# A change to a kernel

A Trainium2 kernel in Tile. Each change is traced through the code before it is run; then its result is given, and at the end why.

## The inputs

From the reference program:

~~~python
kernel_name = 'mk_seq_postln_d1_jaxref_r8_310f0e'
~~~

The reference program's inputs, by name, type and shape:

~~~text
L0_attn_x: float32 [16, 512, 128]
L0_attn_Wq: float32 [128, 128]
L0_attn_Wk: float32 [128, 128]
L0_attn_Wv: float32 [128, 128]
L0_attn_Wo: float32 [128, 128]
L0_attn_G1: float32 [128, 8]
L0_attn_G2: float32 [8, 128]
L0_attn_gamma: float32 [128]
L0_attn_beta: float32 [128]
L0_attn_theta: float32 [16, 1, 8]
L0_ffn_router_w: float32 [8, 128]
L0_ffn_rg: float32 [8, 128, 512]
L0_ffn_ru: float32 [8, 128, 512]
L0_ffn_rd: float32 [8, 512, 128]
L0_ffn_sg: float32 [128, 1024]
L0_ffn_su: float32 [128, 1024]
L0_ffn_sd: float32 [1024, 128]
~~~

## The kernel

This version passes the check below. Parts that the changes do not touch are left out, as marked.

~~~python
import math
from contextlib import ExitStack
import concourse.bass as bass
import concourse.tile as tile
from concourse import mybir
from concourse.bass import ds, ts
from concourse.masks import make_identity
from concourse._compat import with_exitstack
F32 = mybir.dt.float32
I32 = mybir.dt.int32
AF = mybir.ActivationFunctionType
ALU = mybir.AluOpType
AX = mybir.AxisListType
PSUM = bass.MemoryType.PSUM
DRAM = bass.MemoryType.DRAM
ORDERED = {mybir.EngineType.PE, mybir.EngineType.Activation, mybir.EngineType.DVE, mybir.EngineType.Pool}
P = 128
B, N, D = 16, 512, 128
NC = N // P
T = B * N
NT = T // P
E, CAP, IR, IS = 8, 1280, 512, 1024
NS = CAP // P
NSLOT = E * CAP
# ... lines 25 to 29 left out
C1 = 102944.0 / 2 ** 14
C2 = 2.0 * math.pi - C1
MAGIC = 1.5 * 2.0 ** 23
PI_BELOW = 3.141592
HALF = P // 2
# ... lines 35 to 55 left out
):
    nc = tc.nc
    outv = out.rearrange("(t p) d -> p t d", p=P)
    keep = ctx.enter_context(tc.tile_pool(name="keep", bufs=1))
    dram = ctx.enter_context(tc.tile_pool(name="dram", bufs=1, space=DRAM))
    small = ctx.enter_context(tc.tile_pool(name="small", bufs=4))
    hp = ctx.enter_context(tc.tile_pool(name="hid", bufs=3))
# ... lines 63 to 65 left out
    ident = keep.tile([P, P], F32, name="ident")
# ... lines 67 to 73 left out
    base = x1T.rearrange("p (t d) -> p t d", d=D)
# ... lines 75 to 77 left out
    count = keep.tile([P, E], F32, name="count")
# ... lines 79 to 82 left out
    def ln_stats(src, mv, n):
        st = small.tile([P, n, 6], F32, tag="st", name="st")
# ... lines 85 to 96 left out
        nc.scalar.activation(root, var, AF.Sqrt, bias=eps_col)
# ... lines 98 to 100 left out
    def shared_steps(b):
# ... lines 102 to 104 left out
        half = IS // P // 2
        def gate_half(i):
            if i % half == 0:
                h[i // half] = hp.tile([P, half, N], F32, tag="h", name=f"h_{b}_{i}")
# ... lines 109 to 118 left out
        def up_half(i):
            pool, tag = home["u"]
            pu = pool.tile([P, N], F32, tag=tag, name=f"pu_{b}_{i}")
            nc.tensor.matmul(pu, su_sb[:, ts(i, P)], seq, start=True, stop=True)
            nc.vector.tensor_tensor(h[i // half][:, i % half, :], h.pop(("s", i)), pu, ALU.mult)
            latest[0] = h[i // half][:, i % half, 0:1]
        def down_half(c, k):
            if k == 0:
                pool, tag = home["d"]
                h["d"] = pool.tile([P, D], F32, tag=tag, name=f"pd_{b}_{c}")
            pd = h["d"]
            for i in range(k * half, k * half + half):
                nc.tensor.matmul(
                    pd, h[k][:, i - k * half, ts(c, P)], sd_sb[:, i, :], start=(i == 0), stop=(i == IS // P - 1)
                )
            if k == 1:
                t = b * NC + c
                nc.vector.tensor_tensor(base[:, t, :], pd, x1[:, t, 0:D], ALU.add)
                done.add(t)
# ... lines 138 to 147 left out
    latest = [None]
    UP_NS, DOWN_NS = 860, 890
    def shared_order(seqs):
        steps, behind = [], []
        for b in seqs:
            up, down = shared_steps(b)
            steps += up[:4] + behind + up[4:]
            behind = down
        return steps + behind
    feed = shared_order(range(B))
    groups = [(0, 6), (6, 12), (12, 16)]
    with ExitStack() as ph:
        cst = ph.enter_context(tc.tile_pool(name="cst", bufs=1))
        wk1 = ph.enter_context(tc.tile_pool(name="wk1", bufs=1))
# ... lines 162 to 171 stand in the diff
            xts[b] = xT = wk2.tile([P, NC, P + HALF], F32, tag="xT", name=f"xT_{b}")
            nc.sync.dma_start(xT, xt[b])
        def load_x(b):
            xs[b] = x_sb = xp.tile([P, NC, D], F32, tag="x_sb", name=f"x_{b}")
            nc.sync.dma_start(x_sb, x[b].rearrange("(c p) d -> p c d", p=P))
        ordered = ExitStack()
        ordered.enter_context(tc.manual_schedule(engines=ORDERED))
        if True:
            th_row = cst.tile([1, D + HALF], F32, name="th_row")
            nc.scalar.dma_start(th_row, theta.unsqueeze(0))
            W = cst.tile([P, 512], F32, name="W")
            nc.scalar.dma_start(W, wqkv)
            g1t_sb = cst.tile([8, D], F32, name="g1t_sb")
            nc.sync.dma_start(g1t_sb, g1t)
            g2_sb = cst.tile([8, D], F32, name="g2_sb")
            nc.sync.dma_start(g2_sb, g2)
            xts[0] = wk2.tile([P, NC, P + HALF], F32, tag="xT", name="xT_0")
            nc.sync.dma_start(xts[0][:, 0:1], xt[0, :, 0:1])
            nc.sync.dma_start(xts[0][:, 1:], xt[0, :, 1:])
            ones = cst.tile([P, P], F32, name="ones")
            nc.vector.memset(ones, 1.0)
            zcol = cst.tile([P, 1], F32, name="zcol")
            nc.vector.memset(zcol, 0.0)
            half_pi = cst.tile([P, 1], F32, name="half_pi")
            nc.vector.memset(half_pi, math.pi / 2)
            by_turn = cst.tile([1, P], F32, name="by_turn")
            nc.vector.memset(by_turn, 1.0 / (2.0 * math.pi))
            warm = cst.tile([P, 1], F32, name="warm")
            nc.scalar.activation(warm, half_pi, AF.Silu)
            load_x(0)
            wo_sb = cst.tile([P, D], F32, name="wo_sb")
            rw_sb = cst.tile([P, 32], F32, name="rw_sb")
            nc.vector.memset(rw_sb, 0.0)
            gam = cst.tile([P, D], F32, name="gam")
            bet = cst.tile([P, D], F32, name="bet")
            load_xT(1)
            nc.sync.dma_start(wo_sb, wo)
            nc.sync.dma_start(rw_sb[:, 0:E], router_t)
            nc.sync.dma_start(gam, gamma.partition_broadcast(P))
            nc.sync.dma_start(bet, beta.partition_broadcast(P))
            load_x(1)
            posi = cst.tile([P, NC], I32, name="posi")
            nc.gpsimd.iota(posi, pattern=[[P, NC]], base=0, channel_multiplier=1)
            pos = cst.tile([P, 2, NC], F32, name="pos")
            nc.vector.tensor_copy(pos[:, 0, :], posi)
            posj = cst.tile([P, NC], I32, name="posj")
            for at, of in ((0, HALF), (HALF, 0)):
                nc.gpsimd.iota(posj[at : at + HALF, :], pattern=[[P, NC]], base=of, channel_multiplier=1)
# ... lines 220 to 229 stand in the diff
            pth = ps_w.tile([P, M], F32, tag="w", name="pth")
            nc.tensor.matmul(pth, ones[0:1, :], th_row, start=True, stop=True)
            ptu = ps_w.tile([P, M], F32, tag="w", name="ptu")
            nc.tensor.matmul(ptu, by_turn, th_row, start=True, stop=True)
            pg = ps_w.tile([P, D], F32, tag="w", name="pg12")
            nc.tensor.matmul(pg, g1t_sb, g2_sb, start=True, stop=True)
            cst_tok = cst.tile([P, NC, 2, 16, 2, 8], F32, name="cst_tok")
            scratch = hp.tile([P, 10, M], F32, tag="h", name="scratch")
            turns_of = wk1.tile([P, M], F32, tag="o", name="turns_of")
            th_sb = wk1.tile([P, M], F32, tag="w", name="th_sb")
            both = (slice(0, D), 0), (slice(D, M), 1)
            def linear(c, th):
                for m, order in both:
# ... lines 243 to 285 stand in the diff
            bmask = cst.tile([P, 64], F32, name="bmask")
            nc.gpsimd.memset(bmask, 1.0)
            same_head = bmask.rearrange("p (a i u d) -> p a i u d", i=2, u=2, d=8)
            nc.gpsimd.affine_select(
                same_head, same_head, pattern=[[-64, 2], [-16, 2], [-32, 2], [0, 8]], compare_op=ALU.is_ge, fill=0.0,
                base=0, channel_multiplier=1,
            )
            nc.gpsimd.affine_select(
                same_head, same_head, pattern=[[64, 2], [16, 2], [32, 2], [0, 8]], compare_op=ALU.is_ge, fill=0.0,
                base=15, channel_multiplier=-1,
            )
            for at in (0, HALF):
                rows = causal[at : at + HALF, :]
# ... lines 299 to 305 stand in the diff
            startrow = cst.tile([P, E], F32, name="startrow")
            goes_on = {}
            for n in sorted({(b1 - b0) * NC for b0, b1 in groups}):
                goes_on[n] = cst.tile([P, E, n + 1], F32, name=f"goes_on{n}")
            tri = cst.tile([P, P], F32, name="tri")
            toki = cst.tile([P, NT], I32, name="toki")
# ... lines 312 to 321 stand in the diff
            nc.gpsimd.affine_select(
# ... lines 323 to 475 stand in the diff
            po = ps_w.tile([P, NC, D], F32, tag="w", name=f"po_{b}")
            for c in range(NC):
                nc.tensor.matmul(po[:, c, :], oT[:, ts(c, P)], wo_sb, start=True, stop=True)
            nc.gpsimd.tensor_tensor(x_sb, x_sb, bet.unsqueeze(1).to_broadcast([P, NC, D]), ALU.add)
            yield
            o = wk1.tile([P, NC, D], F32, tag="o", name=f"o_{b}")
            nc.vector.scalar_tensor_tensor(o, gate, 1.0, po, ALU.add, ALU.mult)
            yield
            mv = small.tile([P, NC, 2], F32, tag="mv", name="mv")
            ln_stats(o, mv, NC)
            r = rstd_of(mv[:, :, 1], NC, LN_EPS)
            yield
            w = wk1.tile([P, NC, D], F32, tag="w", name=f"w_{b}")
            nb1 = small.tile([P, NC], F32, tag="nb1", name="nb1")
            nc.vector.scalar_tensor_tensor(nb1, mv[:, :, 0], -1.0, r, ALU.mult, ALU.mult)
            for c in range(NC):
                nc.scalar.activation(
                    w[:, c, :], o[:, c, :], AF.Identity, bias=nb1[:, c : c + 1], scale=r[:, c : c + 1]
# ... lines 494 to 497 left out
            nc.vector.tensor_tensor(w, w, gam.unsqueeze(1).to_broadcast([P, NC, D]), ALU.mult)
            nc.vector.tensor_tensor(w, w, x_sb, ALU.add)
# ... lines 500 to 506 left out
            nc.vector.scalar_tensor_tensor(nb, mv2[:, :, 0], -1.0, r2, ALU.mult, ALU.mult)
            def normed_rows(*chunks):
                for c in chunks:
                    nc.scalar.activation(
                        x1[:, b * NC + c, 0:D], w[:, c, :], AF.Identity, bias=nb[:, c : c + 1], scale=r2[:, c : c + 1]
                    )
            normed_rows(0, 1)
            sq = small.tile([P, NC], F32, tag="sq", name="sq")
            nc.vector.tensor_tensor(sq, r2, r2, ALU.mult)
            nc.vector.tensor_tensor(sq, sq, mv2[:, :, 1], ALU.mult)
            nc.vector.tensor_scalar(sq, sq, RMS_EPS, None, ALU.add)
            nc.gpsimd.tensor_tensor(rms[:, mine], sq, neghalf[:, :NC], ALU.pow)
            yield
            normed_rows(2, 3)
            yield
            px1 = ps_w.tile([P, N], F32, tag="w", name=f"px1_{b}")
# ... lines 523 to 528 stand in the diff
                nc.tensor.matmul(
                    plg[32 * c : 32 * c + 32, :], rw_sb, x1T[:, ds(b * N + c * P, P)], start=True, stop=True
                )
            lg = wk1.tile([P, P], F32, tag="lg", name=f"lg_{b}")
            nc.scalar.copy(lg, plg)
            yield
            yield
            plt = ps_w.tile([P, NC, 32], F32, tag="w", name=f"plt_{b}")
            nc.tensor.transpose(plt.rearrange("p c e -> p (c e)"), lg, ident)
            nc.vector.tensor_copy(logits[:, mine, :], plt[:, :, 0:E])
            normed.add(b)
        def route(b0, b1):
            t0, n = b0 * NC, (b1 - b0) * NC
            mine = slice(t0, t0 + n)
            def wide(name):
                return rp.tile([P, n, E], F32, tag=name, name=f"{name}_{b0}")
            def narrow(name):
                return rp.tile([P, n], F32, tag=name, name=f"{name}_{b0}")
            def by_token(t):
                return t.unsqueeze(2).to_broadcast([P, n, E])
            def by_expert(t):
                return t.unsqueeze(1).to_broadcast([P, n, E])
            prob = wide("prob")
            nc.vector.tensor_tensor(prob, logits[:, mine, :], by_token(rms[:, mine]), ALU.mult)
            yield
            top = narrow("top")
# ... lines 555 to 557 left out
            yield "exp"
            nc.scalar.activation(prob, prob, AF.Exp)
            yield "wait"
            tot = narrow("tot")
            nc.vector.tensor_reduce(tot, prob, AX.X, ALU.add)
# ... lines 563 to 565 left out
            nc.vector.tensor_tensor(prob, prob, by_token(tot), ALU.mult)
            yield
            nc.vector.scalar_tensor_tensor(prob, prob, FLT_MIN, prob, ALU.is_ge, ALU.mult)
            yield
            tops = rp.tile([P, 2, n], F32, tag="tops", name=f"tops_{b0}")
            hots = rp.tile([P, 2, n, E], F32, tag="hots", name=f"hots_{b0}")
# ... lines 572 to 590 left out
            both = narrow("both")
# ... lines 592 to 599 left out
            yield "wait"
# ... lines 601 to 604 left out
            tots = rp.tile([P, E, n + 1], F32, tag="tots", name=f"tots_{b0}")
            nc.scalar.copy(tots[:, :, 1:], pin[:, 1].rearrange("p t e -> p e t"))
            inside = rp.tile([P, n, E], F32, tag="sel", name=f"inside_{b0}")
            nc.scalar.copy(inside, pin[:, 0])
            nc.vector.tensor_copy(tots[:, :, 0], count)
            yield
            sums = rp.tile([P, E, n + 1], F32, tag="sums", name=f"sums_{b0}")
            nc.vector.tensor_tensor_scan(
                sums.rearrange("p e t -> p (e t)"), goes_on[n].rearrange("p e t -> p (e t)"),
                tots.rearrange("p e t -> p (e t)"), 0.0, ALU.mult, ALU.add,
            )
            yield
            rank = rp.tile([P, n, E], F32, tag="prob", name=f"rank_{b0}")
            nc.vector.tensor_tensor(rank, sums[:, :, :n].rearrange("p e t -> p t e"), inside, ALU.add)
            nc.vector.tensor_copy(count, sums[:, :, n])
            yield
            nc.vector.tensor_tensor(tmp, rank, by_expert(startrow), ALU.add)
            yield
            nc.vector.scalar_tensor_tensor(tmp, rank, float(CAP), tmp, ALU.is_lt, ALU.mult)
            yield
            nc.vector.tensor_tensor(hots, hots, tmp.unsqueeze(1).to_broadcast([P, 2, n, E]), ALU.mult)
            yield
            slot = rp.tile([P, 2, n], F32, tag="slot", name=f"slot_{b0}")
            nc.vector.tensor_reduce(slot, hots, AX.X, ALU.add)
            yield
            nc.vector.tensor_scalar(idx[:, :, mine], slot, float(NSLOT), None, ALU.add)
            scatters.extend((k, t) for t in range(t0, t0 + n) for k in range(2))
        def scatter(k, t):
            i = nc.gpsimd.indirect_dma_start(
                out=xg_dram[:, :],
                out_offset=bass.IndirectOffsetOnAxis(ap=idx[:, k, t : t + 1], axis=0),
                in_=x1[:, t, :],
                in_offset=None,
                bounds_check=NSLOT - 1,
                oob_is_err=False,
            )
            tc.declare_no_dep(i.ins, group="scatter", reason="rows of different slots")
            tc.add_to_no_dep_group("scatter", i.ins)
        beat = cst.tile([P, 1], F32, name="beat")
        def scatter_behind(column=None):
            if scatters:
                if column is not None:
# ... lines 647 to 652 stand in the diff
        def advance(gens, slot=None):
            for g in list(gens):
                if told.get(id(g)) == slot:
                    told[id(g)] = next(g, gens)
# ... lines 657 to 671 stand in the diff
                g = todo[0][1]
                if told.get(id(g)) not in (None, slot):
                    return
                r = told[id(g)] = next(g, todo)
                if r is todo:
                    todo.pop(0)
                    del told[id(g)]
                if r is not None:
                    return
        def stopped(*what):
            if todo and told.get(id(todo[0][1])) in what:
                told[id(todo[0][1])] = None
# ... lines 684 to 779 stand in the diff
                    fill(fills.pop(0))
                t += 1
        ordered.close()
    with ExitStack() as ph:
        wp = ph.enter_context(tc.tile_pool(name="wexp", bufs=2))
        ep = ph.enter_context(tc.tile_pool(name="eio", bufs=2))
        esp = ph.enter_context(tc.tile_pool(name="esil", bufs=3))
        yp = ph.enter_context(tc.tile_pool(name="yrow", bufs=6))
        gp = ph.enter_context(tc.tile_pool(name="gath", bufs=3))
        fp = ph.enter_context(tc.tile_pool(name="fin", bufs=3))
        ps_g = ph.enter_context(tc.tile_pool(name="ps_g", bufs=3, space=PSUM))
        ps_d = ph.enter_context(tc.tile_pool(name="ps_d", bufs=2, space=PSUM))
# ... lines 792 to 794 left out
        def load_expert(e):
# ... lines 796 to 801 left out
            xg = wp.tile([P, NS, R], F32, tag="xg", name=f"xg_{e}")
            nc.sync.dma_start(xg, xg_dram[ts(e, CAP), :].rearrange("(c p) d -> p c d", p=P))
            got[e] = rg_sb, ru_sb, rd_sb, xg
        xgTs, targets, taken = {}, {}, {}
        def clear_rows(e, o0, n):
            if o0 == 0:
                taken[e] = ok = ep.tile([P, 2, NS], I32, tag="ok", name=f"ok_{e}")
                nc.vector.tensor_scalar(ok[:, 0], slotno, count[:, e : e + 1], -1.0, ALU.is_lt, ALU.mult)
                nc.vector.tensor_scalar(ok[:, 1], slotno, count[:, e : e + 1], float(NOBODY), ALU.is_ge, ALU.mult)
            here = slice(o0 // P, (o0 + n) // P)
            rows = got[e][3][:, here, :].bitcast(I32)
            nc.vector.tensor_tensor(
                rows, rows, taken[e][:, 0, here].unsqueeze(2).to_broadcast([P, n // P, R]), ALU.bitwise_and
            )
        def turn_rows(e, o0, n):
            if o0 == 0:
                xgTs[e] = ep.tile([P, CAP], F32, tag="xgT", name=f"xgT_{e}")
            xg = got[e][3]
            pt = ps_d.tile([P, N], F32, tag="d", name=f"ept_{e}_{o0}")
# ... lines 821 to 823 left out
        def targets_of(e):
            xg = got[e][3]
            mine = float(E - e)
            second = ep.tile([P, NS], F32, tag="second", name=f"second_{e}")
            nc.vector.tensor_scalar(second, xg[:, :, D + 1], mine, None, ALU.not_equal)
            to = ep.tile([P, NS], I32, tag="to", name=f"to_{e}")
# ... lines 830 to 836 left out
        def back(e, h, o0, c):
            to, wt = targets[e]
            at = o0 // P + c
# ... lines 840 to 861 left out
        def add_up(b):
            for k in range(2):
                t0 = b * NC
                m = sum(t in done for t in range(t0, t0 + NC))
                for to, c0, c1 in ((base[:, :, :], 0, m), (x1[:, :, 0:D], m, NC)):
                    if c0 < c1:
                        rows = to[:, t0 + c0 : t0 + c1, :]
# ... lines 869 to 875 left out
        def finish_lot(lot):
# ... lines 877 to 885 left out
            at = begun
# ... lines 887 to 890 left out
            at = begun
# ... lines 892 to 903 left out
        with tc.manual_schedule(engines=ORDERED):
# ... lines 905 to 919 left out
            for e in range(E):
                rg_sb, ru_sb, rd_sb, _ = got[e]
# ... lines 922 to 952 left out
            while feed or ends:
                if feed:
                    _, _, f = feed.pop(0)
# ... lines 956 to 976 left out
def kernel(**inputs):
# ... lines 978 to 987 left out
    first = _np.concatenate([a["Wq"].reshape(D, 16, 8), no_gate, kv[:, :, 0].reshape(D, 16, 8)], axis=2)
# ... lines 989 to 1017 left out
~~~

## The check

Each version is built for the chip and then run in the instruction-level simulator with its race detector on. The run must end, and the outputs must be finite and agree with the reference within bounds. A version can fail by a data race, a semaphore race, a deadlock, NaN or inf, wrong values, a read of memory that it has not written, or a refusal by the build. The simulator fills memory that was never written with NaN and refuses most reads of bytes that still belong to an earlier tile. Tile gives a tile its slot at its first write; tiles of one tag take their slots in the order in which the code first writes them, while other ready work may be reordered; a deadlock over slots is found when the kernel is built.

## Change 1, to the kernel above

~~~diff
--- before.py
+++ after.py
@@ -162,10 +162,10 @@
         wk2 = ph.enter_context(tc.tile_pool(name="wk2", bufs=2))
         wk3 = ph.enter_context(tc.tile_pool(name="wk3", bufs=3))
         xp = ph.enter_context(tc.tile_pool(name="xp", bufs=4))
-        etp = ph.enter_context(tc.tile_pool(name="etp", bufs=8))
+        etp = ph.enter_context(tc.tile_pool(name="etp", bufs=4))
         rp = ph.enter_context(tc.tile_pool(name="route", bufs=1))
-        ps_e = ph.enter_context(tc.tile_pool(name="ps_e", bufs=4, space=PSUM))
-        ps_w = ph.enter_context(tc.tile_pool(name="ps_w", bufs=4, space=PSUM))
+        ps_q = ph.enter_context(tc.tile_pool(name="ps_q", bufs=1, space=PSUM))
+        ps_w = ph.enter_context(tc.tile_pool(name="ps_w", bufs=6, space=PSUM))
         home.update(g=(ps_w, "w"), u=(ps_w, "w"), d=(ps_w, "w"))
         xs, xts = {}, {}
         def load_xT(b):
@@ -220,10 +220,8 @@
             nc.vector.tensor_copy(pos[:, 1, :], posj)
             rowi = cst.tile([P, 1], I32, name="rowi")
             nc.gpsimd.iota(rowi, pattern=[[0, 1]], base=0, channel_multiplier=1)
-            NVP = 4
-            vpads = [cst.tile([P, 8, 2, 40], F32, name=f"vpad{i}") for i in range(NVP)]
-            for vp in vpads[:2]:
-                nc.gpsimd.memset(vp, 0.0)
+            vpads = [cst.tile([P, 2, 8, 2, 40], F32, name=f"vpad{i}") for i in range(2)]
+            nc.gpsimd.memset(vpads[0], 0.0)
             def nought(tile_, n):
                 nc.scalar.copy(tile_, zcol.to_broadcast([P, n]))
             M = D + HALF
@@ -243,43 +241,57 @@
                     nc.scalar.activation(
                         scratch[:, NC + c, m], th[:, m], AF.Copy, scale=pos[:, order, c : c + 1]
                     )
-            linear(0, pth)
-            linear(1, pth)
+            for c in range(2):
+                linear(c, pth)
             nc.scalar.copy(
                 W[:, 0:384].rearrange("p (h n) -> p h n", n=24)[:, :, 8:16], pg.rearrange("p (h d) -> p h d", d=8)
             )
             nc.scalar.copy(th_sb, pth)
-        def angles(c, turns):
-            a, k = scratch[:, c], scratch[:, 8 + c % 2]
-            for m, order in both:
-                nc.vector.tensor_scalar(a[:, m], turns[:, m], pos[:, order, c : c + 1], MAGIC, ALU.mult, ALU.add)
+            for c in range(2, NC):
+                linear(c, th_sb)
+        def angles(q, turns):
+            two = slice(2 * q, 2 * q + 2)
+            a, k = scratch[:, two], scratch[:, 8:10]
+            for c in range(2):
+                for m, order in both:
+                    nc.vector.tensor_scalar(
+                        a[:, c, m], turns[:, m], pos[:, order, 2 * q + c : 2 * q + c + 1], MAGIC, ALU.mult, ALU.add
+                    )
+            yield
             nc.vector.tensor_scalar(k, a, MAGIC, None, ALU.subtract)
-            nc.vector.scalar_tensor_tensor(a, k, -C1, scratch[:, NC + c], ALU.mult, ALU.add)
+            yield
+            nc.vector.scalar_tensor_tensor(
+                a, k, -C1, scratch[:, NC + 2 * q : NC + 2 * q + 2], ALU.mult, ALU.add
+            )
+            yield
             nc.vector.scalar_tensor_tensor(a, k, -C2, a, ALU.mult, ALU.add)
             nc.vector.tensor_scalar(k, a, -PI_BELOW, PI_BELOW, ALU.max, ALU.min)
+            yield
         def by_twos(heads):
             return heads.rearrange("p (a u i) s d -> p a u i s d", u=2, i=2)
-        def sines(c):
-            nc.scalar.activation(scratch[:, NC + c], scratch[:, c], AF.Abs)
-            for s, (from_, scale, bias) in enumerate(
-                [(scratch[:, NC + c], -1.0, half_pi), (scratch[:, 8 + c % 2], 1.0, 0.0)]
-            ):
+        def sines(q):
+            two = slice(2 * q, 2 * q + 2)
+            sizes = scratch[:, NC + 2 * q : NC + 2 * q + 2]
+            nc.scalar.activation(sizes, scratch[:, two], AF.Abs)
+            for s, (from_, scale, bias) in enumerate([(sizes, -1.0, half_pi), (scratch[:, 8:10], 1.0, 0.0)]):
                 nc.scalar.activation(
-                    cst_tok[:, c, 0, :, s, :], from_[:, 0:D].rearrange("p (h d) -> p h d", d=8), AF.Sin,
+                    cst_tok[:, two, 0, :, s, :], from_[:, :, 0:D].rearrange("p c (h d) -> p c h d", d=8), AF.Sin,
                     scale=scale, bias=bias,
                 )
-                nc.scalar.activation(
-                    by_twos(cst_tok[:, c, 1])[:, :, 1, :, s, :],
-                    from_[:, D:].rearrange("p (a i d) -> p a i d", i=2, d=8), AF.Sin, scale=scale, bias=bias,
-                )
-        def same(c):
-            to, of = (by_twos(cst_tok[:, c, a])[:, :, 0].rearrange("p a i s d -> p a (i s d)") for a in (1, 0))
-            nc.vector.tensor_copy(to, of)
+                for c in range(2):
+                    nc.scalar.activation(
+                        by_twos(cst_tok[:, 2 * q + c, 1])[:, :, 1, :, s, :],
+                        from_[:, c, D:].rearrange("p (a i d) -> p a i d", i=2, d=8), AF.Sin, scale=scale, bias=bias,
+                    )
+        def same(q):
+            for c in range(2 * q, 2 * q + 2):
+                to, of = (by_twos(cst_tok[:, c, a])[:, :, 0].rearrange("p a i s d -> p a (i s d)") for a in (1, 0))
+                nc.vector.tensor_copy(to, of)
         if True:
             causal = cst.tile([P, HALF], F32, name="causal")
-            angles(0, ptu)
+            for _ in angles(0, ptu):
+                pass
             nc.vector.tensor_copy(turns_of, ptu)
-            angles(1, turns_of)
             par = cst.tile([P, 2], F32, name="par")
             nc.gpsimd.tensor_tensor(causal[:, 0:1], scratch[:, 8, 0:1], zcol, ALU.mult)
             nc.gpsimd.memset(causal, 1.0)
@@ -299,7 +311,7 @@
                 nc.gpsimd.affine_select(
                     rows, rows, pattern=[[1, HALF]], compare_op=ALU.is_ge, fill=0.0, base=0, channel_multiplier=-1
                 )
-            nc.gpsimd.memset(vpads[2], 0.0)
+            nc.gpsimd.memset(vpads[1], 0.0)
             expi = cst.tile([P, E], I32, name="expi")
             expf = cst.tile([P, E], F32, name="expf")
             first = cst.tile([P, E], F32, name="first")
@@ -312,10 +324,6 @@
             sloti = cst.tile([P, NS], I32, name="sloti")
         def constants_of_routing():
             nc.gpsimd.iota(expi, pattern=[[1, E]], base=0, channel_multiplier=0)
-            nc.vector.tensor_copy(expf, expi)
-            nc.vector.tensor_scalar(first, expf, -1.0, float(E), ALU.mult, ALU.add)
-            nc.vector.tensor_scalar(startrow, expf, float(CAP), float(-NSLOT), ALU.mult, ALU.add)
-            nc.vector.memset(count, 0.0)
             for g in goes_on.values():
                 nc.gpsimd.memset(g, 1.0)
                 nc.gpsimd.memset(g[:, :, 0], 0.0)
@@ -323,153 +331,171 @@
                 tri, ones, pattern=[[1, P]], compare_op=ALU.is_gt, fill=0.0, base=0, channel_multiplier=-1
             )
             nc.gpsimd.iota(toki, pattern=[[P, NT]], base=0, channel_multiplier=1)
+            nc.gpsimd.iota(sloti, pattern=[[P, NS]], base=0, channel_multiplier=1)
+        def constants_as_numbers():
+            nc.vector.tensor_copy(expf, expi)
+            nc.vector.tensor_scalar(first, expf, -1.0, float(E), ALU.mult, ALU.add)
+            nc.vector.tensor_scalar(startrow, expf, float(CAP), float(-NSLOT), ALU.mult, ALU.add)
+            nc.vector.memset(count, 0.0)
             nc.vector.tensor_copy(x1[:, :, D], toki)
-            nc.gpsimd.iota(sloti, pattern=[[P, NS]], base=0, channel_multiplier=1)
             nc.vector.tensor_copy(slotno, sloti)
-        def beginning_done(t):
-            if t == 2:
-                constants_of_routing()
         y_rows = y_dram.rearrange("(p q r s) d -> q p r (s d)", p=P, r=2, s=N // D)
         def fill(i):
             nc.sync.dma_start(y_rows[i], zero.unsqueeze(1).to_broadcast([P, 2, N]))
         fills = list(range(2 * T * D // (P * 2 * N)))
-        hats, qkt, ets, mids, lasts, gates, oTs = {}, {}, {}, {}, {}, {}, {}
-        def project(t):
-            products(t)
-            squash(t)
-            gate(t)
-            spread(t)
-            if t == NC - 1:
-                sines(t)
-            turn(t)
+        hats, qkt, ets, states, gates, oTs = {}, {}, {}, {}, {}, {}
+        NP = NT // 2
+        both_chunks = slice(0, 2)
         pqs, qks = {}, {}
-        def products(t):
-            b, c = divmod(t, NC)
-            pqs[t] = pq = ps_w.tile([P, 16, 32], F32, tag="w", name=f"pq_{t}")
-            nc.tensor.matmul(
-                pq[:, :, 0:24], xts[b][:, c, 0:P], W[:, 0:384].rearrange("p (h n) -> p h n", n=24), start=True, stop=True
-            )
-            nc.tensor.matmul(
-                pq[:, :, 24:32], xts[b][:, c, HALF:], W[:, 384:].rearrange("p (h n) -> p h n", n=8), start=True, stop=True
-            )
-        def squash(t):
-            pq = pqs[t]
-            qks[t] = qk = wk2.tile([P, 2 * D], F32, tag="qk", name=f"qk_{t}")
-            nc.scalar.activation(qk[:, 0:D].rearrange("p (h d) -> p h d", d=8), pq[:, :, 0:8], AF.Silu)
+        def products(p):
+            b, q = divmod(p, 2)
+            pqs[p] = pq = ps_q.tile([P, 2, 16, 32], F32, tag="q", name=f"pq_{p}")
+            for c in range(2):
+                xT = xts[b][:, 2 * q + c]
+                nc.tensor.matmul(
+                    pq[:, c, :, 0:24], xT[:, 0:P], W[:, 0:384].rearrange("p (h n) -> p h n", n=24), start=True, stop=True
+                )
+                nc.tensor.matmul(
+                    pq[:, c, :, 24:32], xT[:, HALF:], W[:, 384:].rearrange("p (h n) -> p h n", n=8), start=True, stop=True
+                )
+        def squash(p, chunks=both_chunks):
+            pq = pqs[p][:, chunks]
+            if p not in qks:
+                qks[p] = wk1.tile([P, 2, 2 * D], F32, tag="qk", name=f"qk_{p}")
+            qk = qks[p][:, chunks]
+            nc.scalar.activation(qk[:, :, 0:D].rearrange("p c (h d) -> p c h d", d=8), pq[:, :, :, 0:8], AF.Silu)
             for u in range(2):
                 nc.scalar.activation(
-                    qk[:, D:].rearrange("p (a u i d) -> p a u i d", u=2, i=2, d=8)[:, :, u],
-                    pq[:, 0:8, 16 + 8 * u : 24 + 8 * u].rearrange("p (a i) d -> p a i d", i=2), AF.Silu,
+                    qk[:, :, D:].rearrange("p c (a u i d) -> p c a u i d", u=2, i=2, d=8)[:, :, :, u],
+                    pq[:, :, 0:8, 16 + 8 * u : 24 + 8 * u].rearrange("p c (a i) d -> p c a i d", i=2), AF.Silu,
                 )
-        def gate(t):
-            b, c = divmod(t, NC)
-            pq = pqs[t]
-            if c == 0:
+        def gate(p):
+            b, q = divmod(p, 2)
+            if q == 0:
                 gates[b] = wk2.tile([P, NC, D], F32, tag="gate", name=f"gate_{b}")
             nc.scalar.activation(
-                gates[b][:, c, :].rearrange("p (h d) -> p h d", d=8), pq[:, :, 8:16], AF.Tanh, scale=0.5
-            )
-        def spread(t):
-            pq = pqs[t]
-            vp, v = vpads[t % NVP], pq[:, 8:16, 16:32].rearrange("p k (u d) -> p k u d", u=2)
+                gates[b][:, 2 * q : 2 * q + 2, :].rearrange("p c (h d) -> p c h d", d=8), pqs[p][:, :, :, 8:16],
+                AF.Tanh, scale=0.5,
+            )
+        def spread(p):
+            vp, v = vpads[p % 2], pqs.pop(p)[:, :, 8:16, 16:32].rearrange("p c k (u d) -> p c k u d", u=2)
             for half in range(2):
                 mine = slice(HALF * half, HALF * half + HALF)
                 for u in range(2):
-                    nc.scalar.copy(vp[mine, :, half ^ u, 8 * u : 8 * u + 8], v[mine, :, u, :])
-        def turn(t):
-            c, qk = t % NC, qks.pop(t)
-            if t < NC:
-                same(t)
-            hats[t] = hat = wk2.tile([P, 2, 2 * D], F32, tag="hat", name=f"hat_{t}")
+                    nc.scalar.copy(vp[mine, :, :, half ^ u, 8 * u : 8 * u + 8], v[mine, :, :, u, :])
+        def turn(p, chunks=both_chunks):
+            q = p % 2
+            if p not in hats:
+                hats[p] = wk2.tile([P, 2, 2, 2 * D], F32, tag="hat", name=f"hat_{p}")
+            mine = slice(2 * q + chunks.start, 2 * q + chunks.stop)
             nc.vector.tensor_tensor(
-                hat.rearrange("p a (h s d) -> p (a h) s d", s=2, d=8),
-                qk.rearrange("p (h d) -> p h d", d=8).unsqueeze(2).to_broadcast([P, 32, 2, 8]),
-                cst_tok[:, c].rearrange("p a h s d -> p (a h) s d"),
+                hats[p][:, chunks].rearrange("p c a (h s d) -> p (c a h) s d", s=2, d=8),
+                qks[p][:, chunks].rearrange("p c (h d) -> p (c h) d", d=8).unsqueeze(2).to_broadcast(
+                    [P, 32 * (chunks.stop - chunks.start), 2, 8]
+                ),
+                cst_tok[:, mine].rearrange("p c a h s d -> p (c a h) s d"),
                 ALU.mult,
             )
-        def turn_over(t):
-            hat = hats[t]
-            pt = ps_w.tile([P, 2, 2, P], F32, tag="w", name=f"pt_{t}")
-            for a in range(2):
+        def turn_over(p):
+            hat = hats[p]
+            pk = ps_w.tile([P, 2, 2, P], F32, tag="w", name=f"pk_{p}")
+            pt = ps_w.tile([P, 2, 2, P], F32, tag="w", name=f"pt_{p}")
+            for to, a in ((pk, 1), (pt, 0)):
+                for c in range(2):
+                    for s in range(2):
+                        nc.tensor.transpose(to[:, c, s, :], hat[:, c, a, ts(s, P)], ident)
+            kT = wk1.tile([P, 2, 2, P], F32, tag="kT", name=f"kT_{p}")
+            nc.scalar.copy(kT, pk)
+            q2 = wk1.tile([P, 2, 2, 2, 2, HALF], F32, tag="q2", name=f"q2_{p}")
+            halves = pt.rearrange("p c s (h n) -> p (c s h) n", h=2)
+            for i in range(2):
+                nc.scalar.activation(
+                    q2.rearrange("p c s h i n -> p (c s h) i n")[:, :, i, :], halves, AF.Copy, scale=par[:, i : i + 1]
+                )
+            qT = wk2.tile([P, 2, 2, P], F32, tag="qT", name=f"qT_{p}")
+            nc.scalar.copy(qT, pt)
+            qkt[p] = (kT, q2, qT)
+        def remember(p):
+            q = p % 2
+            hat, vp = hats.pop(p), vpads[p % 2]
+            n = 4 if q == 0 else 3
+            pst = ps_w.tile([P, 4, 2, 64], F32, tag="w", name=f"pst_{p}")
+            for c in range(2):
                 for s in range(2):
-                    nc.tensor.transpose(pt[:, a, s, :], hat[:, a, ts(s, P)], ident)
-            kT = wk2.tile([P, 2, P], F32, tag="kT", name=f"kT_{t}")
-            nc.scalar.copy(kT, pt[:, 1])
-            q2 = wk2.tile([P, 2, 2, 2, HALF], F32, tag="q2", name=f"q2_{t}")
-            halves = pt[:, 0].rearrange("p a (h n) -> p a h n", h=2)
-            for i in range(2):
-                nc.scalar.activation(q2[:, :, :, i, :], halves, AF.Copy, scale=par[:, i : i + 1])
-            qT = wk3.tile([P, 2, P], F32, tag="qT", name=f"qT_{t}")
-            nc.scalar.copy(qT, pt[:, 0])
-            qkt[t] = (kT, q2, qT)
-        def remember(t):
-            b, c = divmod(t, NC)
-            hat, vp = hats.pop(t), vpads[t % NVP]
-            pst = [ps_w.tile([P, 2, 64], F32, tag="w", name=f"pst_{t}_{half}") for half in range(2)]
-            for s in range(2):
-                for i in range(4):
-                    for half in range(2 if c + 1 < NC else 1):
-                        rows = slice(HALF * (half ^ i % 2), HALF * (half ^ i % 2) + HALF)
-                        nc.tensor.matmul(
-                            pst[half][32 * i : 32 * i + 32, s, :], hat[rows, 1, ds(s * P + 32 * i, 32)],
-                            vp[rows, 4 * s : 4 * s + 4, half, 0:16], start=True, stop=True,
-                        )
-            mask = bmask.unsqueeze(1).to_broadcast([P, 2, 64])
-            state = lasts.get(t - 1) if c > 0 else None
-            for half, kept in enumerate((mids, lasts) if c + 1 < NC else (mids,)):
-                kept[t] = new = wk3.tile([P, 2, 64], F32, tag=f"state{half}", name=f"state_{t}_{half}")
-                add = new if state is None else wk2.tile([P, 2, 64], F32, tag=f"add{half}", name=f"add_{t}_{half}")
-                nc.vector.tensor_tensor(add, pst[half], mask, ALU.mult)
-                if state is not None:
-                    nc.gpsimd.tensor_tensor(new, state, add, ALU.add)
-                state = new
-        def energies(t):
-            kT, q2, _ = qkt[t]
-            pes = {(a, half): ps_e.tile([P, 2, 2, HALF], F32, tag="e", name=f"pe_{t}_{a}_{half}")
-                   for a in range(2) for half in range(2)}
-            for s in range(2):
-                for g in range(4):
-                    rows = slice(32 * g, 32 * g + 32)
-                    for k in range(2):
-                        mine = slice(HALF * k, HALF * k + HALF)
-                        half = k ^ g % 2
-                        nc.tensor.matmul(
-                            pes[g // 2, half][mine, s], kT[rows, s, mine], q2[rows, s, half],
-                            start=(s == 0), stop=(s == 1),
-                        )
-            ets[t] = {}
+                    for i in range(4):
+                        for half in range(min(n - 2 * c, 2)):
+                            rows = slice(HALF * (half ^ i % 2), HALF * (half ^ i % 2) + HALF)
+                            nc.tensor.matmul(
+                                pst[32 * i : 32 * i + 32, 2 * c + half, s, :], hat[rows, c, 1, ds(s * P + 32 * i, 32)],
+                                vp[rows, c, 4 * s : 4 * s + 4, half, 0:16], start=True, stop=True,
+                            )
+            states[p] = st = wk2.tile([P, 4, 2, 64], F32, tag="state", name=f"state_{p}")
+            nc.vector.tensor_tensor(
+                st[:, 0:n].rearrange("p h s v -> p (h s) v"), pst[:, 0:n].rearrange("p h s v -> p (h s) v"),
+                bmask.unsqueeze(1).to_broadcast([P, 2 * n, 64]), ALU.mult,
+            )
+        def sum_states(p):
+            q, st = p % 2, states[p]
+            if q > 0:
+                nc.gpsimd.tensor_tensor(st[:, 0], states[p - 1][:, 3], st[:, 0], ALU.add)
+            for h in range(1, 4 if q == 0 else 3):
+                nc.gpsimd.tensor_tensor(st[:, h], st[:, h - 1], st[:, h], ALU.add)
+        def energies(p):
+            kT, q2, _ = qkt[p]
+            pes = {(a, half): ps_w.tile([P, 2, 2, 2, HALF], F32, tag="w", name=f"pe_{p}_{a}_{half}")
+                   for half in range(2) for a in range(2)}
+            for c in range(2):
+                for s in range(2):
+                    for g in range(4):
+                        rows = slice(32 * g, 32 * g + 32)
+                        for k in range(2):
+                            mine = slice(HALF * k, HALF * k + HALF)
+                            half = k ^ g % 2
+                            nc.tensor.matmul(
+                                pes[g // 2, half][mine, c, s], kT[rows, c, s, mine], q2[rows, c, s, half],
+                                start=(c == 0 and s == 0), stop=(c == 1 and s == 1),
+                            )
+            ets[p] = {}
             for half in range(2):
                 for a in range(2):
-                    ets[t][a, half] = et = etp.tile([P, 2, 2, HALF], F32, tag="et", name=f"et_{t}_{a}_{half}")
+                    ets[p][a, half] = et = etp.tile([P, 2, 2, 2, HALF], F32, tag="et", name=f"et_{p}_{a}_{half}")
                     nc.vector.tensor_tensor(
-                        et.rearrange("p s i n -> p (s i) n"), pes[a, half].rearrange("p s i n -> p (s i) n"),
-                        causal.unsqueeze(1).to_broadcast([P, 4, HALF]), ALU.mult,
+                        et.rearrange("p c s i n -> p (c s i) n"), pes[a, half].rearrange("p c s i n -> p (c s i) n"),
+                        causal.unsqueeze(1).to_broadcast([P, 8, HALF]), ALU.mult,
                     )
-        def values(t):
-            b, c = divmod(t, NC)
-            et, vp = ets.pop(t), vpads[t % NVP].rearrange("p k h d -> p (k h d)")
-            _, _, qT = qkt.pop(t)
-            pout = ps_w.tile([P, P], F32, tag="w", name=f"pout_{t}")
-            for half in range(2):
-                cols = slice(HALF * half, HALF * half + HALF)
-                state = mids.pop(t) if half else lasts.pop(t - 1, None)
-                for g in (0, 2, 1, 3) if state is not None else ():
-                    s, a = divmod(g, 2)
-                    nc.tensor.matmul(
-                        pout[32 * g : 32 * g + 32, cols], state[:, s, ts(a, 32)], qT[:, s, cols],
-                        start=(half == 0), stop=False,
-                    )
-                for i in range(2):
-                    for g in (0, 2, 1, 3):
+        def values(p):
+            b, q = divmod(p, 2)
+            et = ets.pop(p)
+            _, _, qT = qkt.pop(p)
+            pout = ps_w.tile([P, 2, P], F32, tag="w", name=f"pout_{p}")
+            begun_ = False
+            for c in range(2):
+                vp = vpads[p % 2][:, c].rearrange("p k h d -> p (k h d)")
+                for half in range(2):
+                    cols = slice(HALF * half, HALF * half + HALF)
+                    h = 2 * c + half
+                    state = states[p][:, h - 1] if h > 0 else states[p - 1][:, 3] if q > 0 else None
+                    for g in (0, 2, 1, 3) if state is not None else ():
                         s, a = divmod(g, 2)
-                        at = 40 * (2 * (2 * g + i) + half) - 16 * i
                         nc.tensor.matmul(
-                            pout[32 * g : 32 * g + 32, cols], vp[:, at : at + 32], et[a, half][:, s, i, :],
-                            start=(c == 0 and half == 0 and i == 0), stop=(half == 1 and i == 1),
+                            pout[32 * g : 32 * g + 32, c, cols], state[:, s, ts(a, 32)], qT[:, c, s, cols],
+                            start=not begun_, stop=False,
                         )
-            if c == 0:
+                    begun_ = begun_ or state is not None
+                    for i in range(2):
+                        for g in (0, 2, 1, 3):
+                            s, a = divmod(g, 2)
+                            at = 40 * (2 * (2 * g + i) + half) - 16 * i
+                            nc.tensor.matmul(
+                                pout[32 * g : 32 * g + 32, c, cols], vp[:, at : at + 32], et[a, half][:, c, s, i, :],
+                                start=not begun_, stop=(h == 3 and i == 1),
+                            )
+                        begun_ = True
+            if q > 0:
+                states.pop(p - 1)
+            if q == 0:
                 oTs[b] = wk2.tile([P, N], F32, tag="oT", name=f"oT_{b}")
-            nc.scalar.copy(oTs[b][:, ts(c, P)], pout)
+            nc.scalar.copy(oTs[b][:, ts(q, 2 * P)], pout)
         def after(b):
             mine = slice(b * NC, b * NC + NC)
             oT, gate, x_sb = oTs.pop(b), gates.pop(b), xs.pop(b)
@@ -523,6 +549,7 @@
             for c in range(NC):
                 nc.tensor.transpose(px1[:, ts(c, P)], x1[:, b * NC + c, 0:D], ident)
             nc.scalar.copy(x1T[:, ts(b, N)], px1)
+            ready[b] = place[0] + 2
             yield "narrow"
             plg = ps_w.tile([P, P], F32, tag="w", name=f"plg_{b}")
             for c in range(NC):
@@ -647,6 +674,7 @@
                     nc.gpsimd.tensor_tensor(beat, column, neghalf[:, 0:1], ALU.mult)
                 scatter(*scatters.pop(0))
         scatters = []
+        place = [0]
         ready = {}
         turns, todo, told = [], [], {}
         normed = set()
@@ -657,15 +685,11 @@
                     if told[id(g)] is gens:
                         gens.remove(g)
                         del told[id(g)]
-        def shared(t, n=1):
-            ns = 0
-            for _ in range(n):
-                if feed and ready.get(feed[0][0], 10 ** 9) <= t:
-                    _, took, f = feed.pop(0)
-                    f()
-                    ns += took
-            return ns
-        def sprinkle(t, n, slot=None):
+        def shared():
+            place[0] += 1
+            if feed and ready.get(feed[0][0], 10 ** 9) <= place[0]:
+                feed.pop(0)[2]()
+        def sprinkle(n, slot=None):
             for _ in range(n):
                 if not todo or todo[0][0] not in normed:
                     return
@@ -684,96 +708,110 @@
                 return True
             return False
         if True:
+            rest = angles(1, turns_of)
             products(0)
-            products(1)
+            squash(0, slice(0, 1))
             sines(0)
-            squash(0)
+            squash(0, slice(1, 2))
+            next(rest)
+            same(0)
             turn(0)
             nc.vector.tensor_scalar(rowi, rowi, 16, None, ALU.bitwise_and)
             bitf = cst.tile([P, 1], F32, name="bitf")
             nc.vector.tensor_copy(bitf, rowi)
             nc.vector.tensor_scalar(par[:, 0:1], bitf, -1.0 / 16, 1.0, ALU.mult, ALU.add)
             nc.vector.tensor_scalar(par[:, 1:2], bitf, 1.0 / 16, None, ALU.mult)
-            nc.vector.memset(vpads[3], 0.0)
+            gate(0)
             spread(0)
-            gate(0)
-            linear(2, th_sb)
+            turn_over(0)
+            for _ in rest:
+                pass
+            products(1)
+            remember(0)
+            sum_states(0)
+            squash(1)
             sines(1)
-            turn_over(0)
-            angles(2, turns_of)
-            remember(0)
-            squash(1)
+            energies(0)
+            same(1)
             turn(1)
+            gate(1)
             spread(1)
-            gate(1)
-            energies(0)
-            products(2)
-            sines(2)
-            squash(2)
-            spread(2)
-            gate(2)
-            turn(2)
             turn_over(1)
-            remember(1)
-            linear(3, th_sb)
-            angles(3, turns_of)
             nc.vector.tensor_scalar(wo_sb, wo_sb, 0.5, None, ALU.mult)
-            for t in range(1, NT + 1):
-                coming, here, left = 0 <= t + 2 < NT, 0 <= t < NT, 0 <= t - 1 < NT
+            for p in range(1, NP + 1):
+                coming, here = p + 1 < NP, p < NP
                 stopped("wait")
                 if coming:
-                    if (t + 2) % NC == 0 and 2 <= (t + 2) // NC + 1 < B:
-                        load_xT((t + 2) // NC + 1)
-                        load_x((t + 2) // NC + 1)
-                    project(t + 2)
-                if t == 2:
+                    b, q = divmod(p + 1, 2)
+                    if q == 0 and 2 <= b + 1 < B:
+                        load_xT(b + 1)
+                        load_x(b + 1)
+                    products(p + 1)
+                    squash(p + 1)
+                    gate(p + 1)
+                if p == 1:
                     nc.sync.dma_start(sg_sb, sg)
                     nc.sync.dma_start(su_sb, su)
                     nc.sync.dma_start(sd_sb, sd.rearrange("(c p) d -> p c d", p=P))
-                shared(t)
-                sprinkle(t, 1)
-                if 0 <= t + 1 < NT:
-                    turn_over(t + 1)
-                shared(t)
+                shared()
+                if coming:
+                    turn(p + 1)
                 advance(turns)
+                sprinkle(2)
+                values(p - 1)
+                advance(turns, "narrow")
                 if here:
-                    energies(t)
+                    remember(p)
+                    energies(p)
+                if coming:
+                    spread(p + 1)
+                scatter_behind(ets[p][0, 0][:, 0, 0, 0, 0:1] if here else latest[0])
+                scatter_behind()
+                if here:
+                    sum_states(p)
+                shared()
+                advance(turns)
+                sprinkle(2)
+                shared()
+                stopped("wait")
+                if coming:
+                    turn_over(p + 1)
+                advance(turns)
+                sprinkle(2)
                 if stopped("exp"):
-                    sprinkle(t, 1)
-                if left:
-                    values(t - 1)
-                if left:
-                    scatter_behind(oTs[(t - 1) // NC][:, ds((t - 1) % NC * P, 1)])
+                    sprinkle(1)
+                shared()
+                if scatters:
+                    scatter_behind(latest[0])
                     scatter_behind()
-                if 0 <= t + 1 < NT:
-                    remember(t + 1)
-                advance(turns, "narrow")
                 advance(turns)
-                sprinkle(t, 3)
-                beginning_done(t)
-                if left and (t - 1) % NC == NC - 1:
-                    b = (t - 1) // NC
+                sprinkle(2)
+                if p == 6:
+                    constants_of_routing()
+                if p == 7:
+                    constants_as_numbers()
+                if p % 2 == 0:
+                    b = p // 2 - 1
                     turns.append(after(b))
-                    ready[b] = t + 7
                     for b0, b1 in groups:
                         if b == b1 - 1:
                             todo.append((b, route(b0, b1)))
-            t, over, waited = NT + 1, 12, 0
-            zero = vpads[0].rearrange("p a b d -> p (a b d)")[:, 0:N]
+            t, over, waited = 1, 12, 0
+            zero = vpads[0].rearrange("p c a b d -> p (c a b d)")[:, 0:N]
             nought(zero, N)
             while turns or todo or scatters or fills or over:
                 if not (turns or todo or scatters or fills):
                     over -= 1
-                shared(t)
+                shared()
                 waited = waited + 1 if todo and told.get(id(todo[0][1])) == "wait" else 0
                 if waited > 3:
                     stopped("wait")
                 if stopped("exp"):
-                    sprinkle(t, 1)
+                    sprinkle(1)
                 if t % 2 == 0:
                     advance(turns, "narrow")
                     advance(turns)
-                sprinkle(t, 2 - t % 2)
+                sprinkle(2 - t % 2)
                 if t % 2 == 0:
                     scatter_behind(latest[0])
                 if t % 4 == 1 and fills:
~~~

### Trace

1. The hunks, in order.
 - Pools: `etp` goes from 8 to 4 buffers. `ps_e` goes, `ps_q` (1) comes, and `ps_w` goes from 4 to 6.
 - `vpads`: two tiles of `[P,2,8,2,40]` replace four.
 - `angles`/`sines`/`same`: now per pair of chunks, the first two on `scratch` rows; `angles` is a generator.
 - `vpads[1]` memset moved; routing constants split into `constants_of_routing` and `constants_as_numbers`.
 - Token body: `products` to `values` work on pairs `p`; tags q, qk, hat, kT, q2, qT, state, et and w; `pst` becomes one tile.
 - `ready[b]` is set in `after`; `place` is a counter; `shared`/`sprinkle` lose `t`.
 - Main loop rewritten over `NP = 32` pairs; tail adapted.

2. Do the PSUM tiles fit? `pq` is `[P,2,16,32]` F32 = 1024 words = 4096 bytes = 2 banks. `ps_w` holds six one-bank tags: `pk`, `pt`, `pst`, `pe` and `po` are each 512 words = 2048 bytes. 2 + 6 = 8 banks, exactly what exists. Each `pq` matmul stays inside one `c`, hence one bank.

3. SBUF growth: `hat` gains 4 KiB, `qT` gains 1 KiB (2 x 2 KiB against 3 x 1 KiB). The states drop from 3 + 2 KiB to 4 KiB. `et`, `vpads`, `q2`, `kT` and `qk` come out equal. Net is about +4 KiB. The full total cannot be formed from the printed lines.

4. Constants of the angles. `scratch` rows: 0..3 are `a`, 4..7 are `linear`, 8..9 are `k`. `linear(2)` and `linear(3)` write rows 6 and 7 before `rest` reads `scratch[:, 6:8]`. Does `angles(1)` spoil `k` before `sines(0)` reads it? `next(rest)` stops at the first yield, having written only rows 2:4. The first write of 8:10 comes after `sines(0)` in the code, so Tile's WAR dependency orders it. `sines(1)` follows `for _ in rest: pass`.

5. Shapes of `turn`. `hats[p][:, chunks]` flattens (c a h) to 2*2*16 = 64 rows of 2x8; `qks` flattens to 64 rows of 8, broadcast by 2; `cst_tok[:, mine]` gives 64x2x8. The three agree. For p=0, `squash(0, slice(0, 1))` and `squash(0, slice(1, 2))` fill both halves of `qk_0` before `turn(0)`.

6. Single-buffer tags.
 - `qk_{p+1}` is written by `squash(p+1)` after `turn(p)` of the trip before.
 - `kT_{p+1}` and `q2_{p+1}` come in `turn_over(p+1)`, after `energies(p)`.
 - `pq_{p+1}` comes after `spread(p)`; in the prologue `products(1)` follows `spread(0)`.
 - At p=1, `values(0)` reads `vpads[0]` before `spread(2)` rewrites it. At p=31, `coming` is false. At p=32, `values(31)` precedes `nought(zero, N)`.
 
 No written order demands a slot before its earlier reader.

7. `state` has two buffers. `state_2` at p=2 takes the slot of `state_0`, last read by `values(1)`, which precedes `remember(2)` in that trip. For q=1, n is 3 and `values` reads at most `states[p][:, 2]`. No unwritten row is read.

8. Could six `w` slots deadlock under ordered engines? At odd p the first `advance(turns)` writes `po`, whose reader comes at a later advance; `energies` takes four `pe`; a `pd` may stand between two `shared()` calls. That makes 1 + 4 + 1 = 6, which fits. Whether a routing `pin` is also held across a yield depends on left-out lines, so nothing is claimed from it.

9. `energies`: tile (a, half) is written by g=2a with k=half and by g=2a+1 with k=half^1. So within one bank, each 64-partition half is fed by only one 32-row strip of the array, for all c and s. The first pair has `start` true on both halves, and later columns find clear bits and overwrite. Different row tiles share a bank here, but always in different quadrants.

10. `values`: `state` and `vp` have 128 rows, so there is no row tiling. `begun_` stays false through a whole g loop, so all four quadrants receive one start; c=1 columns then find clear bits. This is sound.

11. `remember`: the old code made `pst = [ps_w.tile(... ) for half in range(2)]`, one bank per half. Now there is one `pst`, with
 `rows = slice(HALF * (half ^ i % 2), ...)` and output `pst[32 * i : 32 * i + 32, 2 * c + half, s, :]`.
 By hand at p=0, c=0, s=0:
 - i=0, half=0: rows 0..63, partitions 0..31, columns 0..63.
 - i=0, half=1: rows 64..127, partitions 0..31, columns 128..191.
 - i=1, half=0: rows 64..127, partitions 32..63.
 - i=1, half=1: rows 0..63, partitions 32..63.

 The first two are adjacent on the PE queue. They have 64-row operands at different start rows, so they are different row tiles, and they write one bank and one quadrant. In the old code, quadrant i of bank `half` saw only one row tile, since `half ^ i % 2` was fixed there.

12. Does anything order the two? Both are TensorE instructions writing disjoint columns. The Trainium skill's PSUM page says different row tiles cannot access the same bank at once and that software must keep them apart; writes from different row tiles into one bank × quadrant raise a collision, measured at four or more fp32 columns per matmul, and each matmul here has 64. The TensorE tiling section says matmuls in distinct row groups run concurrently, about 4 ns apart. Tile gives two TensorE instructions queue order only, and that is no protection across row tiles; two live tiles would sit in separate banks, but here there is one tile. No wait or intervening matmul separates the pair. The fault stands.

13. A middle trip, p=15 (q=1): n=3, so c=0 again issues both halves and c=1 only half 0. The same pairs recur. The first occurrence is `remember(0)` in the prologue.

14. Remaining places. `constants_as_numbers` at p=7 precedes the first `todo`, appended at p=12. `place` is defined before any call of `after`. `scatter_behind(ets[p][0, 0][:, 0, 0, 0, 0:1])` indexes five dimensions correctly.

15. Ranking: the row-tile collision in `pst` comes at the first `remember` and on every schedule, because the two matmuls are neighbours. The slot question of step 8 stays unproven. The forecast is a PSUM bank conflict, reported as a data race; the doubt is how strictly the check treats two PE row tiles.

Verdict before the run: it fails with a data race (chance of passing: 24 in 100).

### Result

The version deadlocked.

~~~text
DeadlockException: Deadlock detected!
Tile xT_6_1948 (needed by I-1949, InstDMACopy from kernel.py::173) is waiting for a slot of tag 'xT' of pool 'wk2' (bufs=2); all of that tag's slots are held by xT_4_1098, xT_5_1517.
Tile x_6_1950 (needed by I-1951, InstDMACopy from kernel.py::176) is waiting for a slot of tag 'x_sb' of pool 'xp' (bufs=4); all of that tag's slots are held by x_2_404, x_3_731, x_4_1100, x_5_1519.
Tile gate_4_1530 (needed by I-1531, InstActivation from kernel.py::376) is waiting for a slot of tag 'gate' of pool 'wk2' (bufs=2); all of that tag's slots are held by gate_2_742, gate_3_1111.
Tile pe_7_1_1_1630 (needed by I-1636, InstMatmult from kernel.py::454) is waiting for a slot of tag 'w' of pool 'ps_w' (bufs=6); all of that tag's slots are held by pe_7_0_0_1627, pe_7_0_1_1629, pe_7_1_0_1628, pg_0_2_1532, po_2_1547, pout_6_1553.
If the tiles on a line above must be live at the same time, raise bufs= for their tag or give some of them another tag.
  line 1052, in kernel: with _tile.TileContext(nc) as tc:
~~~

## Trying a fix

All six `w` slots are held by `pg_0_2`, `po_2`, `pout_6` and three `pe_7` tiles, so `pe_7_1_1` cannot be written. At p=7 `gate(8)` opens `gate_4` in a two-slot tag that `gate_2` and `gate_3` hold. `gate_2` is last read by the `o` product of `after(2)`, written at the second `advance(turns)`. That DVE product stands behind the `et` products of `energies(7)`, which need `pe_7_1_1`. The copy of `pout_6`, and likely the left-out reader of `pg_0_2`, stand behind `gate_4` on ScalarE. The ring closes. Change 1 set it off by placing `gate(8)` before the two advances that bring `after(2)` to that product. The x and xT waits follow from the stall. A repair must open the gate after that product. `spread(p + 1)` pops `pqs`, so it moves too; a third gate buffer would cost 2 KiB of unknown space.

~~~diff
--- before.py
+++ after.py
@@ -749,5 +749,4 @@
                     products(p + 1)
                     squash(p + 1)
-                    gate(p + 1)
                 if p == 1:
                     nc.sync.dma_start(sg_sb, sg)
@@ -764,6 +763,4 @@
                     remember(p)
                     energies(p)
-                if coming:
-                    spread(p + 1)
                 scatter_behind(ets[p][0, 0][:, 0, 0, 0, 0:1] if here else latest[0])
                 scatter_behind()
@@ -772,4 +769,7 @@
                 shared()
                 advance(turns)
+                if coming:
+                    gate(p + 1)
+                    spread(p + 1)
                 sprinkle(2)
                 shared()
~~~

`gate_4` now comes after the last reader of `gate_2`, so ScalarE frees `pg_0_2` and `pout_6` before it waits. One `po`, four `pe` and one `pd` still fill six slots; a routing tile held there would make seven. `pq` is held longer, but `products(p + 2)` comes only in the next trip, after `spread(p + 1)`. The row tiles of `pst` in step 11 and the SBUF total remain the main doubts. Chance of passing: 62 in 100.

The patched version failed with a data race.

~~~text
PsumBankConflict: PSUM bank conflict (core 0): PE WRITE(pst_0_282) and the earlier PE WRITE(pst_0_282) both use PSUM bank 4, partitions 0-31, and nothing orders them: the earlier instruction is PE instruction #20 and engine PE is only synchronized with PE instructions through #7. PSUM collision: two Tensor Engine matmuls from different row tiles (stationary operands at SBUF partitions 0 and 64, tiling mode 64x32) write the same PSUM bank quadrant (partitions 0-31 and 0-31) without ordering. The PE array runs different row tiles of one tiling mode concurrently; on trn2 this is NRT error 1004 (PSUM_COLLISION) at 4 or more fp32 columns per matmul and silently wrong sums at 1-2 columns. Order the two with a semaphore wait, or put them on different banks. (neuron-cc's scheduler fences such pairs, in a pass concourse does not run; Tile serializes the accesses to each PSUM bank.)
[cut]
~~~

### A second try, on top of the first

The first fault is gone: the kernel now builds, and the fault of step 11 that the deadlock hid shows. The message names `pst_0_282` twice, bank 4, partitions 0-31, row tiles at SBUF partitions 0 and 64. In `remember(0)`, c=0, s=0, i=0, half 0 takes `rows` 0 to 63 and half 1 takes 64 to 127. Both write `pst[0:32]` of one bank, in different columns. Queue order does not order row tiles, and change 1 merged the two tiles that kept the halves apart. The repair gives each half its own `w` tile again. In the bank of one half, quadrant i then sees only the row tile `half ^ i % 2`, for every c and s. The mask product reads row h of the state from tile h % 2, chunk h // 2. `energies` already keeps its row tiles in different quadrants.

~~~diff
--- before.py
+++ after.py
@@ -420,5 +420,5 @@
             hat, vp = hats.pop(p), vpads[p % 2]
             n = 4 if q == 0 else 3
-            pst = ps_w.tile([P, 4, 2, 64], F32, tag="w", name=f"pst_{p}")
+            pst = [ps_w.tile([P, 2, 2, 64], F32, tag="w", name=f"pst_{p}_{half}") for half in range(2)]
             for c in range(2):
                 for s in range(2):
@@ -427,12 +427,12 @@
                             rows = slice(HALF * (half ^ i % 2), HALF * (half ^ i % 2) + HALF)
                             nc.tensor.matmul(
-                                pst[32 * i : 32 * i + 32, 2 * c + half, s, :], hat[rows, c, 1, ds(s * P + 32 * i, 32)],
+                                pst[half][32 * i : 32 * i + 32, c, s, :], hat[rows, c, 1, ds(s * P + 32 * i, 32)],
                                 vp[rows, c, 4 * s : 4 * s + 4, half, 0:16], start=True, stop=True,
                             )
             states[p] = st = wk2.tile([P, 4, 2, 64], F32, tag="state", name=f"state_{p}")
-            nc.vector.tensor_tensor(
-                st[:, 0:n].rearrange("p h s v -> p (h s) v"), pst[:, 0:n].rearrange("p h s v -> p (h s) v"),
-                bmask.unsqueeze(1).to_broadcast([P, 2 * n, 64]), ALU.mult,
-            )
+            for h in range(n):
+                nc.vector.tensor_tensor(
+                    st[:, h], pst[h % 2][:, h // 2], bmask.unsqueeze(1).to_broadcast([P, 2, 64]), ALU.mult
+                )
         def sum_states(p):
             q, st = p % 2, states[p]
~~~

Each bank and quadrant of `pst` now has one row tile, so the reported pair lies in two banks. Every state row read is written, for n=3 as for n=4. The state takes two `w` slots instead of one, beside at most `po`, `pd` and `pout`, and its products free both, and the ScalarE copy that of `pout`, before the last `pe` needs one, so six still suffice. A fault later in the simulated run, or a wrong value, could still show. Chance of passing: 80 in 100.

The patched version passed the check.

The pass confirms the two patches together on the check; the patched version was not run on a chip. The row-tile fault is cured by separate banks, and gate order by program order, with no check loosened. Given up are the early place of `gate(p + 1)` and `spread(p + 1)` and the single mask product, now three or four. The forecasts' slot counts, "at most `po`, `pd` and `pout`" included, rest on left-out routing and shared-step lines, and so does the reader of `pg_0_2` that the first try places on ScalarE. "A repair must open the gate after that product" is too strict: the third gate buffer named there would also open this ring, since `gate_4` could then take the slot of `gate_1`.

## Why change 1 failed

By the section on the check, a slot is given at first write, so its last reader must be reachable before the reusing write. In the first kernel two plain advances at t=5 put the read of `gate_0` before `gate(8)` at t=6, and `energies` drew on `ps_e`.

The second rule is that of step 12; one `pst` bank per half kept it there.

On a chip. The build stops while the instructions are being ordered, so no program exists and nothing reaches a chip.

The trace in hindsight. Step 6 went wrong. It ran through `qk`, `kT`, `q2` and `pq` and concluded "No written order demands a slot before its earlier reader", but never visited `gates[b] = wk2.tile(...)`. The place of `turns.append` and the first `yield` of `after` show the inversion.

Step 8 counted "1 + 4 + 1 = 6, which fits". It left out `pout_6`, whose `nc.scalar.copy` cannot run while ScalarE is stopped; with `po_2`, `pg_0_2` and four `pe` tiles the count is 7. The "six one-bank tags" of step 2 are six slots of the one tag `w`. At p=5 the same gate inversion leaves `po_1` and `pout_4` plus four `pe`, six in all, if no shared step is yet ready.

Steps 11 and 12 found a real fault, which the first try's run reported once the build no longer stopped. Step 15 ranked it above the slot question and forecast a data race, but the build comes before the simulated run, so the deadlock was met first. In the patched version `pst[half]` gives each quadrant of a bank one row tile.

To carry over. When a change merges PSUM pools or re-times the loop of an in-order schedule, check for every tag, with one buffer or several, that the read freeing a slot is issued before the write that reuses it. Where it is not, count every tile whose reader sits behind the stopped engine as still held. A deadlock at build can hide a collision that a merged PSUM tile brings.
